# A change to a kernel

A Trainium2 kernel in raw Bass. Each change is traced through the code before it is run; then its result is given, and at the end why.

## The inputs

From the reference program:

~~~python
kernel_name = 'mk_decoder_postln_d1_seqx_r4_c090d8'
~~~

The reference program's inputs, by name, type and shape:

~~~text
x: float32 [4, 512, 512]
ctx_2048: float32 [4, 64, 512]
L0_attn_Wq: float32 [512, 512]
L0_attn_Wk: float32 [512, 512]
L0_attn_Wv: float32 [512, 512]
L0_attn_Wo: float32 [512, 512]
L0_xattn_ln_w: float32 [512]
L0_xattn_ln_b: float32 [512]
L0_xattn_wq: float32 [2048, 512]
L0_xattn_wq_scale: float32 []
L0_xattn_q_in_scale: float32 [512]
L0_xattn_wqx: float32 [2048, 512]
L0_xattn_wqx_scale: float32 []
L0_xattn_qx_in_scale: float32 [512]
L0_xattn_wk: float32 [1024, 512]
L0_xattn_wk_scale: float32 []
L0_xattn_k_in_scale: float32 [512]
L0_xattn_wv: float32 [1024, 512]
L0_xattn_wv_scale: float32 []
L0_xattn_v_in_scale: float32 [512]
L0_xattn_w_kv_x: float32 [2048, 512]
L0_xattn_qln_w: float32 [128]
L0_xattn_qln_b: float32 [128]
L0_xattn_kln_w: float32 [128]
L0_xattn_kln_b: float32 [128]
L0_xattn_qxln_w: float32 [128]
L0_xattn_qxln_b: float32 [128]
L0_xattn_kxln_w: float32 [128]
L0_xattn_kxln_b: float32 [128]
L0_xattn_wproj: float32 [512, 4096]
L0_xattn_proj_w_scale: float32 []
L0_xattn_proj_in_scale: float32 []
L0_xattn_proj_smooth: float32 [4096]
L0_ffn_w_gate_up: float32 [4096, 512]
L0_ffn_w_down: float32 [512, 2048]
~~~

## The kernel

This version passes the check below. Parts that the changes do not touch are left out, as marked.

~~~python
from contextlib import ExitStack
import concourse.bass as bass
from concourse import mybir
F32 = mybir.dt.float32
F16 = mybir.dt.float16
BF16 = mybir.dt.bfloat16
U16 = mybir.dt.uint16
ALU = mybir.AluOpType
ACT = mybir.ActivationFunctionType
AX = mybir.AxisListType
RADD = bass.bass_isa.ReduceOp.add
RMAX = bass.bass_isa.ReduceOp.max
P = 128
NB = 4
S = 512
D = 512
KT = D // P
ST = S // P
NG = 8
SC = 64
F = 2048
FT = F // P
EPS = 1e-5
FP8_MAX = 448.0
FP8_TINY = 2.0 ** -6
# ... lines 26 to 33 stand in the diff
class Chain:
    def __init__(self, eng, sem):
        self.eng, self.sem, self.base, self.n = eng, sem, 0, 0
    def do(self, ins):
        ins.then_inc(self.sem, 1)
        self.n += 1
    def sync(self):
        self.eng.wait_ge(self.sem, self.base + self.n)
def build(nc, a, out):
    ctx = ExitStack()
    with ctx:
        def sem(name):
            return ctx.enter_context(nc.semaphore(name))
        def sb(stack, name, shape, dt=F32):
            return stack.enter_context(nc.sbuf_tensor(name, shape, dt))
        bank = [ctx.enter_context(nc.psum_tensor(f"bank{i}", [P, 512], F32)) for i in range(8)]
        S0, S1, T0, T1, OB, P0, P1, MB = bank
# ... lines 51 to 58 left out
        srel = sb(ctx, "srel", [P, 4, KT])
# ... lines 60 to 70 left out
        smT = sb(ctx, "smT", [P, NG, 4])
        rsT = sb(ctx, "rsT", [P, NG, 4])
# ... lines 73 to 95 left out
        XQ = sb(stageAB, "XQ", [P, 4, KT, NB * S], BF16)
        stA = ExitStack()
        Wq, Wk, Wv, Wo = (sb(stA, f"W{c}", [P, KT, D]) for c in "qkvo")
        xT = sb(stA, "xT", [P, 2, KT, S])
        qm = sb(stA, "qm", [P, ST, D])
        kA = sb(stA, "kA", [P, ST, D])
        vT = sb(stA, "vT", [P, KT, S])
        pA = sb(stA, "pA", [P, KT, D])
        xn = sb(stA, "xn", [P, ST, D])
        xL = sb(stA, "xL", [P, KT, S])
        mxA = sb(stA, "mxA", [P, KT])
        suA = sb(stA, "suA", [P, KT])
# ... lines 108 to 116 stand in the diff
        cT = sb(stB, "cT", [P, KT, NB * SC])
        raw = sb(stB, "raw", [P, D])
        nq = sb(stB, "nq", [P, 2, D])
        KV = sb(stB, "KV", [P, 2, ST, 256])
        kn = sb(stB, "kn", [P, ST, P])
        kxr = sb(stB, "kxr", [P, P])
        VB = sb(stB, "VB", [P, 4, 256])
        kxn = sb(stB, "kxn", [P, P])
        qT = sb(stB, "qT", [P, 4, S])
        kT = sb(stB, "kT", [P, S])
        kxT = sb(stB, "kxT", [P, P])
        pr = sb(stB, "pr", [P, 2, S])
        prT = sb(stB, "prT", [P, 2, ST, 2, P])
        px = sb(stB, "px", [P, ST, 2, SC])
        pxT = sb(stB, "pxT", [P, ST, P])
        nmx = sb(stB, "nmx", [P, ST, 2])
        su = sb(stB, "su", [P, ST, 4])
        ri = sb(stB, "ri", [P, 2])
        xmx = sb(stB, "xmx", [P, ST, 2])
        rix = sb(stB, "rix", [P, ST, 2])
        cq = sb(stB, "cq", [P, 2, D], BF16)
        wa = sb(stB, "wa", [P, (W1 + W2)])
        stB.close()
# ... lines 140 to 156 left out
        bnC = sb(stC, "bnC", [P, 2, 6])
        mvC = sb(stC, "mvC", [P, 2, 2])
        vC = sb(stC, "vC", [P, 2])
        rsC = sb(stC, "rsC", [P, 2])
        padC = sb(stC, "padC", [P, 1])
        stC.close()
        names = """small_loaded x_loaded w_loadedq w_loadedk w_loadedv w_loadedo ctx_loaded
            wst_loaded wkx_loaded wpst_loaded
            ident_set insc_ready hlq_ready insc_max smax_ready gain_ready
            dve_own pool_own
            qA_made kA_made sA_made vA_made mA_made yA_made xA_turned
            qA_out kA_out pA_exp vA_out mA_out xA_out
            maxA_ready pA_scaled yA_added varA_ready rstdA_ready xn_ready xq_ready
            scores_made proj_q_made proj_kv_made kvx_made av_made pt_made qt_made kt_made kxt_made
            xs_made pxt_made out_made
            max_ready exp_done raw_out kv_out kvx_out qt_out kt_out kxt_out ob_out pt_out pxt_out xexp_done
            bn_ready stats_ready nq_ready pr_scaled xs_sub px_scaled cq_ready acc_done
            wh_ready wl_ready wp_ready vx_cleared vx_copied
            abs_loaded abs_made abs_added abs_ready absum_ready tern_scaled tern_int tern_made
            xi_added xi_made xit_made xit_out gu_made silu_done h_made hr_added hb_ready ht_made ht_out dn_made y_ready
            varX_ready varY_ready rstdX_ready rstdY_ready yo_ready""".split()
        s = {n: sem(n) for n in names}
        chunk_loaded = [sem(f"chunk_loaded{i}") for i in range(NCH)]
        out_stored = [sem(f"out_stored{i}") for i in range(2)]
        xt_loaded = [sem(f"xt_loaded{i}") for i in range(2)]
        block = ctx.enter_context(nc.Block())
        TT = NB * NG
        def tern(c):
# ... lines 185 to 190 stand in the diff
        def _(sp):
            def load_xT(b, slot):
                sp.dma_start(xT[:, slot], a["xT"][b].rearrange("(k p) n -> p k n", p=P)).then_inc(xt_loaded[slot], 16)
            load_xT(0, 0)
            sp.dma_start(Wq[:], ktile(a["Wq"])).then_inc(s["w_loadedq"], 16)
            sp.dma_start(Wk[:], ktile(a["Wk"])).then_inc(s["w_loadedk"], 16)
            sp.dma_start(Wv[:], ktile(a["Wv"])).then_inc(s["w_loadedv"], 16)
            for dst, name in ((lnc[:], "lnc"), (insc[:], "insc"), (hln[:], "hln"), (scal[:], "scal"), (smT[:].rearrange("p g c -> p (g c)"), "smooth")):
                sp.dma_start(dst, a[name]).then_inc(s["small_loaded"], 16)
            sp.dma_start(Wo[:], ktile(a["Wo"])).then_inc(s["w_loadedo"], 16)
            for b in range(NB):
                sp.dma_start(x1[:, b * ST:(b + 1) * ST], a["x"][b].rearrange("(t p) n -> p t n", p=P)).then_inc(s["x_loaded"], 16)
            load_xT(1, 1)
            for b in range(2, NB):
                sp.wait_ge(s["vA_made"], ST * (b - 1))
# ... lines 206 to 215 stand in the diff
                sp.dma_start(wkx[:], a["wkvx"][g].rearrange("(k p) n -> p k n", p=P)).then_inc(s["wkx_loaded"], 16)
            def load_out(g):
                if g:
                    sp.wait_ge(s["wp_ready"], g)
                sp.dma_start(wpst[:], a["wproj"][g].rearrange("(k p) n -> p k n", p=P)).then_inc(s["wpst_loaded"], 16)
            def copy_vx(u):
                even, odd = (2 * u) % 4, (2 * u + 1) % 4
                sp.wait_ge(s["kvx_out"], u + 1)
                sp.dma_start(VB[SC:P, even, P:2 * P], VB[0:SC, even, 0:P]).then_inc(s["vx_copied"], 16)
                sp.dma_start(VB[0:SC, odd, 0:P], VB[SC:P, odd, P:2 * P]).then_inc(s["vx_copied"], 16)
            abs1 = a["wgu"].rearrange("(n r) (c w) -> n (r c) w", n=TT, w=W1)
            abs2 = a["wdn"].rearrange("(n r) (c w) -> n (r c) w", n=TT, w=W2)
            def load_abs(n, first=False):
                if not first:
                    sp.wait_ge(s["abs_made"], n)
# ... lines 231 to 242 stand in the diff
                    copy_vx((n + 1) // 2)
                if b == 0 and g + 1 < NG:
# ... lines 245 to 254 stand in the diff
                if c >= NCH:
                    sp.wait_ge(s["tern_int"], c - NCH + 1)
                dst = wch[:, c % NCH, :]
                if c < 8:
                    src = ktile(a["wgu"])[:, c // 2, (c % 2) * F:(c % 2 + 1) * F]
                else:
                    src = ktile(a["wdn"])[:, (c - 8) * 4:(c - 7) * 4, :]
                    dst = dst.rearrange("p (k n) -> p k n", k=4)
                sp.dma_start(dst, src).then_inc(chunk_loaded[c % NCH], 16)
            ov = out.rearrange("b (t p) n -> (b t) p n", p=P)
            sp.wait_ge(s["yo_ready"], 1)
            sp.dma_start(ov[0], yo[:, 0]).then_inc(out_stored[0], 16)
            sp.wait_ge(s["yo_ready"], 2)
            sp.dma_start(ov[1], yo[:, 1]).then_inc(out_stored[1], 16)
            for t2 in range(1, NB * ST // 2):
                for par in range(2):
                    sp.wait_ge(s["yo_ready"], t2 * 2 + (par + 1))
                    sp.dma_start(ov[t2 * 2 + par], yo[:, par]).then_inc(out_stored[par], 16)
            for par in range(2):
                sp.wait_ge(out_stored[par], 16 * NB * ST // 2)
        @block.tensor
        def _(pe):
            mm = nc.tensor.matmul
            def product(dst, lhs, rhs, n=KT):
                for k in range(n):
                    ins = mm(dst, lhs(k), rhs(k), start=(k == 0), stop=(k == n - 1))
# ... lines 281 to 319 left out
                pe.wait_ge(s["mA_out"], KT * b + KT)
                for i in range(ST):
                    product(bank[i][:], lambda f: vT[:, f, i * P:(i + 1) * P], lambda f: qm[:, f, :]).then_inc(s["yA_made"], 1)
            pe.wait_ge(s["ident_set"], 2)
# ... lines 324 to 355 stand in the diff
                    ins = mm(P1[:, 0:256], cT[:, k, (u % 2) * P:(u % 2 + 1) * P], wkx[:, k, :], start=(k == 0), stop=(k == KT - 1))
                ins.then_inc(s["kvx_made"], 1)
            def turn_q(n, j):
                pe.wait_ge(s["nq_ready"], 4 * n + j + 1)
                for h in range(4):
                    ins = nc.tensor.transpose(MB[:, h * P:(h + 1) * P], nq[:, j % 2, h * P:(h + 1) * P], identf[:])
                ins.then_inc(s["qt_made"], 1)
            def turn_k(n):
                pe.wait_ge(s["nq_ready"], 4 * n + 3)
                for t in range(ST):
                    ins = nc.tensor.transpose(MB[:, t * P:(t + 1) * P], kn[:, t, :], identf[:])
                ins.then_inc(s["kt_made"], 1)
            def turn_kx(n):
# ... lines 369 to 371 left out
                nc.tensor.transpose(P1[:, 256:256 + P], kxn[:, :], identf[:]).then_inc(s["kxt_made"], 1)
            def av(T):
# ... lines 374 to 377 left out
                for t in range(ST):
                    mm(OB[:, 0:2 * P], KV[:, n % 2, t, P:2 * P], prT[:, st % 2, t, :, :].rearrange("p h s -> p (h s)"),
# ... lines 380 to 383 left out
                for h in range(2):
                    ins = mm(OB[:, (2 + h) * P:(3 + h) * P], VB[:, n % 4, h * P:(h + 1) * P], pxT[:, st, :], start=True, stop=True)
                ins.then_inc(s["av_made"], 1)
            def project_out(T):
                pe.wait_ge(s["cq_ready"], T + 1)
                for c in range(4):
                    ins = mm(P0[:, :], cq[:, T % 2, c * P:(c + 1) * P], wp[:, c, :], start=(c == 0), stop=(c == 3))
                ins.then_inc(s["out_made"], 1)
            pe.wait_ge(s["xA_out"], KT * NB)
            pe.wait_ge(s["yA_added"], ST * NB)
            pe.wait_ge(s["xq_ready"], KT * (NB - 1))
# ... lines 395 to 407 stand in the diff
                    turn_q(0, j - 1)
            pe.wait_ge(s["qt_out"], 3)
            turn_k(0)
            turn_kx(0)
            def pair(g, b, first, last):
                n = 4 * g + b
                nxt = not (last and b == 3)
                for st in range(ST):
# ... lines 416 to 427 stand in the diff
                        pe.wait_ge(s["pt_out"], 2 * T - 1)
                        for t in range(ST):
                            ins = nc.tensor.transpose(T0[:, t * P:(t + 1) * P], px[:, t, :, :].rearrange("p h c -> p (h c)"), identf[:])
                        ins.then_inc(s["pxt_made"], 1)
                    def next_proj():
# ... lines 433 to 447 stand in the diff
                        project_out(T - 2)
                    for h in range(2):
                        pe.wait_ge(s["pr_scaled"], 2 * T + h + 1)
                        if st == 1 and h == 0:
                            pe.wait_ge(s["pxt_out"], n + 1)
                        elif T:
                            pe.wait_ge(s["pt_out"], 2 * T + (h - 1))
                        for t in range(ST):
# ... lines 456 to 472 stand in the diff
                        if b == 0 and st == 2:
                            pe.wait_ge(s["wp_ready"], g + 1)
                        if T >= 3:
# ... lines 476 to 483 stand in the diff
                                if b == 3:
# ... lines 485 to 491 stand in the diff
                            for h in range(2):
                                ins = mm(MB[:, (t * 2 + h) * SC:(t * 2 + h + 1) * SC], qT[:, 2 + h, t * P:(t + 1) * P],
                                         kxT[:, (b % 2) * SC:(b % 2 + 1) * SC], start=True, stop=True)
# ... lines 495 to 505 stand in the diff
                for b in range(NB):
                    pair(g, b, False, False)
            for b in range(NB):
                pair(NG - 1, b, False, True)
# ... lines 510 to 522 left out
            def gate_up(t, par, first):
                pe.wait_ge(s["xit_out"], t + 1)
                for j in range(4):
                    for half in range(2):
                        dst = bank[(2 * j + half) % 4]
                        if j >= 2 or not first:
                            if half == 0:
# ... lines 530 to 532 left out
                        col = half * F + j * D
                        for k in range(KT):
                            ins = mm(dst[:], xiT[:, par, k, :], wgu[:, k, col:col + D], start=(k == 0), stop=(k == KT - 1))
                        ins.then_inc(s["gu_made"], 1)
            def down(t, first, x_par):
                for u in range(2):
# ... lines 539 to 541 left out
                    half = bank[4 + u][:, :].bitcast(BF16)
                    for c in range(8):
                        ins = nc.tensor.transpose(half[:, c * P:(c + 1) * P], hb[:, (8 * u + c) * P:(8 * u + c + 1) * P], identb[:])
                    ins.then_inc(s["ht_made"], 1)
                if x_par is not None:
# ... lines 547 to 549 left out
                for c in range(FT):
                    if c % 8 == 0:
                        pe.wait_ge(s["ht_out"], 2 * t + c // 8 + 1)
                    ins = mm(bank[6][:], hT[:, c, :], wdn[:, c, :], start=(c == 0), stop=(c == FT - 1))
# ... lines 554 to 561 left out
            def two_tiles(t0, first, last):
                for par in range(2):
                    t = t0 + par
                    if not (last and par == 1):
                        gate_up(t + 1, 1 - par, False)
                    down(t, first and par == 0, None if last else par)
# ... lines 568 to 572 left out
        def _(act):
            act_f = nc.scalar.activation
            def copy(dst, src):
                return act_f(dst, src, ACT.Copy)
            def x_out(b):
                for k in range(KT):
# ... lines 579 to 581 left out
                    act_f(xL[:, k, :], bank[4 + k][:], ACT.Identity, bias=lnc[:, 1, k:k + 1], scale=lnc[:, 0, k:k + 1]).then_inc(s["xA_out"], 1)
            act.wait_ge(s["small_loaded"], 16 * 5)
            for b in range(NB):
# ... lines 585 to 592 left out
                for e in range(KT):
                    act.wait_ge(s["maxA_ready"], KT * b + e + 1)
                    act_f(pA[:, e, :], bank[4 + e][:], ACT.Exp, bias=mxA[:, e:e + 1], scale=0.25, accum_out=suA[:, e:e + 1]).then_inc(s["pA_exp"], 1)
                for f in range(KT):
                    act.wait_ge(s["vA_made"], KT * b + f + 1)
                    copy(vT[:, f, :], bank[f][:]).then_inc(s["vA_out"], 1)
                for f in range(KT):
# ... lines 600 to 612 stand in the diff
                    ins = copy(wp[:, c, :], wpst[:, c, :])
                ins.then_inc(s["wp_ready"], 1)
            def raw_kv(n, j, par):
# ... lines 616 to 618 left out
                copy(raw[:, :], P0[:, :]).then_inc(s["raw_out"], 1)
                kv_copy(n, j, par)
            def kv_copy(n, part, par):
                if KVPART[part]:
                    act.wait_ge(s["proj_kv_made"], 3 * n + part + 1)
                    lo, hi = KVPART[part][0], KVPART[part][-1] + 1
                    copy(KV[:, par, lo:hi, :].rearrange("p t c -> p (t c)"), P1[:, 0:256 * (hi - lo)]).then_inc(s["kv_out"], 1)
            def kvx_out(u):
                act.wait_ge(s["kvx_made"], u + 1)
                copy(kxr[:, :], P1[:, 0:P])
                for half in range(2):
                    lo = half * SC
                    ins = copy(VB[lo:lo + SC, (2 * u + half) % 4, half * P:(half + 1) * P], P1[lo:lo + SC, P:2 * P])
                ins.then_inc(s["kvx_out"], 1)
            def qt_out(n, j):
                act.wait_ge(s["qt_made"], 4 * n + j + 1)
                for c in range(2):
                    ins = act_f(qT[:, 2 * c:2 * c + 2, j * P:(j + 1) * P], MB[:, c * 256:(c + 1) * 256].rearrange("p (h s) -> p h s", h=2),
                                ACT.Identity, scale=hlq[:, 2 * c:2 * c + 1], bias=hlq[:, 2 * c + 1:2 * c + 2])
                ins.then_inc(s["qt_out"], 1)
            def kt_out(n):
                act.wait_ge(s["kt_made"], n + 1)
                act_f(kT[:, :], MB[:, :], ACT.Identity, scale=hln[:, 2:3], bias=hln[:, 3:4]).then_inc(s["kt_out"], 1)
            def kxt_out(u):
                act.wait_ge(s["kxt_made"], u + 1)
                act_f(kxT[:, :], P1[:, 256:256 + P], ACT.Identity, scale=hln[:, 6:7], bias=hln[:, 7:8]).then_inc(s["kxt_out"], 1)
# ... lines 645 to 651 stand in the diff
                raw_kv(0, j, 0)
                if j:
                    qt_out(0, j - 1)
            kt_out(0)
# ... lines 656 to 658 left out
            def sum_abs(g, b, n, first):
# ... lines 660 to 662 left out
                act_f(wa[:, 0:W1], wa[:, 0:W1], ACT.Abs, accum_out=asum[:, b, 0:1])
                act_f(wa[:, W1:W1 + W2], wa[:, W1:W1 + W2], ACT.Abs, accum_out=asum[:, b, 1:2]).then_inc(s["abs_made"], 1)
            def ob_out(T):
# ... lines 666 to 668 left out
                for c in range(4):
                    ins = act_f(yb[:, T % 2, c * P:(c + 1) * P], OB[:, c * P:(c + 1) * P], ACT.Copy, scale=rsT[:, T // 16, c:c + 1])
                ins.then_inc(s["ob_out"], 1)
            def pair(g, b, first, last):
                n = 4 * g + b
                nxt = not (last and b == 3)
                for st in range(ST):
                    T = 4 * n + st
                    for h in range(2):
# ... lines 678 to 680 left out
                        act_f(pr[:, h, :], SB_[h][:], ACT.Exp, bias=nmx[:, st, h:h + 1], accum_out=su[:, st, h:h + 1]).then_inc(s["exp_done"], 1)
                    if st == 1:
                        act.wait_ge(s["pxt_made"], n + 1)
# ... lines 684 to 693 stand in the diff
                        act.wait_ge(s["pt_made"], 2 * T + h + 1)
# ... lines 695 to 707 stand in the diff
                        sum_abs(g, b, n, first)
# ... lines 709 to 716 stand in the diff
                        act.wait_ge(s["xs_sub"], n + 1)
# ... lines 718 to 725 stand in the diff
                for b in range(NB):
                    pair(g, b, False, False)
            for b in range(NB):
                pair(NG - 1, b, False, True)
# ... lines 730 to 735 left out
            def xi_out(t, par):
# ... lines 737 to 739 left out
                act_f(xib[:], xi[:], ACT.Copy, bias=-INT_ROUND).then_inc(s["xi_made"], 1)
            def silu(t, par, j, first=False):
# ... lines 742 to 744 left out
                act_f(hs[:, j % 2, :], bank[(2 * j) % 4][:], ACT.Silu, scale=am2[:, par, 0:1]).then_inc(s["silu_done"], 1)
            def hb_out(t, j, first):
# ... lines 747 to 749 left out
                act_f(hb[:, j * D:(j + 1) * D], hi_[:, j * D:(j + 1) * D], ACT.Copy, bias=-INT_ROUND).then_inc(s["hb_ready"], 1)
# ... lines 751 to 756 left out
            for c in range(12):
                act.wait_ge(s["tern_scaled"], c + 1)
                act_f(tern(c), wch[:, c % NCH, :], ACT.Copy, bias=-INT_ROUND).then_inc(s["tern_int"], 1)
# ... lines 760 to 765 left out
            def two_tiles(t0, first, last):
                for par in range(2):
                    t = t0 + par
                    f = first and par == 0
                    more = not (last and par == 1)
                    for j in range(4):
                        hb_out(t, j, f)
                    for j in range(4):
                        if more:
                            silu(t + 1, 1 - par, j)
                        if j == 2 and not last:
                            xi_out(t + 2, par)
                    h_out(t, f)
                    if not last:
# ... lines 780 to 785 left out
        def _(dve):
            v = nc.vector
            own = Chain(dve, s["dve_own"])
            def fp8_round(src, rscale, dst, done=None):
                own.do(v.tensor_scalar(yb0[:], src, rscale, FP8_MAX, ALU.mult, ALU.min))
# ... lines 791 to 795 left out
                own.do(v.tensor_scalar(yck[:, 0], ymag[:], FP8_TINY, FP8_ROUND, ALU.max, ALU.mult))
# ... lines 797 to 799 left out
                ins = v.tensor_tensor(dst, ysum[:], yck[:, 0], ALU.subtract)
                if done is None:
# ... lines 802 to 806 left out
            own.do(v.tensor_scalar(hlq[:, 0:2], hln[:, 0:2], float(P) ** -0.5, None, ALU.mult))
            own.do(v.tensor_scalar(hlq[:, 2:4], hln[:, 4:6], float(P) ** -0.5, None, ALU.mult))
# ... lines 809 to 812 left out
            for c in range(4):
                ins = v.tensor_scalar(srel[:, c, :], insc[:, c, :], rsmax[:, c:c + 1], None, ALU.mult)
            ins.then_inc(s["insc_ready"], 1)
            for slot, c in ((0, Q), (1, Q), (2, QX), (3, QX), (4, K), (5, K)):
                own.do(v.tensor_tensor(gain[:, slot:slot + 1], scal[:, c:c + 1], smax[:, c:c + 1], ALU.mult))
            own.do(v.memset(gain[:, 6:7], 1.0))
            own.do(v.tensor_tensor(vgain[:], scal[:, V:V + 1], smax[:, V:V + 1], ALU.mult))
            own.do(v.tensor_tensor(pscale[:], scal[:, 4:5], scal[:, 5:6], ALU.mult))
            own.do(v.reciprocal(rsT[:], smT[:]))
            own.sync()
            own.do(v.tensor_tensor(gain2[:], gain[:], gain[:], ALU.mult))
# ... lines 824 to 826 left out
            v.tensor_scalar(geps[:], gain[:], EPS, None, ALU.mult).then_inc(s["hlq_ready"], 1)
            v.tensor_scalar(rsT[:, :, 0:2], rsT[:, :, 0:2], vgain[:, 0:1], None, ALU.mult).then_inc(s["gain_ready"], 1)
            own.sync()
            def quant_x(b, k):
                dve.wait_ge(s["xA_out"], KT * b + k + 1)
                for c in range(4):
                    fp8_round(xL[:, k, :], rinsc[:, c, k:k + 1], XQ[:, c, k, b * S:(b + 1) * S],
                              s["xq_ready"] if c == 3 else None)
            def ln_rows(src, dst, done, each, rows):
# ... lines 836 to 843 left out
                for t in range(ST):
                    ins = v.tensor_scalar(dst(t), src(t), mv[:, t, 0:1], rstd[:, t:t + 1], ALU.subtract, ALU.mult)
# ... lines 846 to 850 left out
            for b in range(NB):
# ... lines 852 to 854 left out
                for e in range(KT):
# ... lines 856 to 858 left out
                    v.tensor_scalar(mxA[:, e:e + 1], riA[:, e:e + 1], -0.25, None, ALU.mult).then_inc(s["maxA_ready"], 1)
                for e in range(KT):
# ... lines 861 to 863 left out
                    v.tensor_scalar(pA[:, e, :], pA[:, e, :], riA[:, e:e + 1], None, ALU.mult).then_inc(s["pA_scaled"], 1)
# ... lines 865 to 868 left out
                    dve.wait_ge(s["yA_made"], ST * b + i + 1)
                    v.tensor_tensor(x1[:, b * ST + i, :], bank[i][:], x1[:, b * ST + i, :], ALU.add).then_inc(s["yA_added"], 1)
                dve.wait_ge(s["yA_added"], ST * b + ST)
# ... lines 872 to 885 stand in the diff
                    v.bn_stats(bnB[:, h, :], raw[:, h * P:(h + 1) * P])
                slots = list(range(4))
                for i, t in enumerate(KVPART[j]):
# ... lines 889 to 901 left out
            def head_norm(n, j, par):
                dve.wait_ge(s["stats_ready"], 4 * n + j + 1)
                if j == 0 and n % 2 == 0:
                    v.tensor_scalar(kxn[:, :], kxr[:, :], mvB[:, 6, 0:1], rdev[:, 6:7], ALU.subtract, ALU.mult)
                for i, t in enumerate(KVPART[j]):
                    v.tensor_scalar(kn[:, t, :], KV[:, par, t, 0:P], mvB[:, 4 + i, 0:1], rdev[:, 4 + i:5 + i], ALU.subtract, ALU.mult)
                for h in range(4):
                    ins = v.tensor_scalar(nq[:, j % 2, h * P:(h + 1) * P], raw[:, h * P:(h + 1) * P], mvB[:, h, 0:1], rdev[:, h:h + 1],
                                          ALU.subtract, ALU.mult)
                ins.then_inc(s["nq_ready"], 1)
            def scale_rows(T, st):
                for h in range(2):
# ... lines 914 to 916 left out
                    v.tensor_scalar(pr[:, h, :], pr[:, h, :], ri[:, h:h + 1], None, ALU.mult).then_inc(s["pr_scaled"], 1)
            def round_terms(T):
# ... lines 919 to 924 left out
                own.do(v.tensor_scalar(yck[:, par], ymag[:], FP8_TINY, FP8_ROUND, ALU.max, ALU.mult))
# ... lines 926 to 930 left out
                v.tensor_tensor(cq[:, par, :], ysum[:], yck[:, par], ALU.subtract).then_inc(s["cq_ready"], 1)
            def accumulate(T, slot):
                dve.wait_ge(s["out_made"], T + 1)
                v.scalar_tensor_tensor(out=x1[:, slot, :], in0=P0[:, :], scalar=pscale[:, 0:1], in1=x1[:, slot, :],
                                       op0=ALU.mult, op1=ALU.add).then_inc(s["acc_done"], 1)
            dve.wait_ge(s["yA_made"], ST * NB)
# ... lines 937 to 943 stand in the diff
                if j < 3:
                    head_norm(0, j, 0)
            def pair(g, b, first, last):
                n = 4 * g + b
                nxt = not (last and b == 3)
                for st in range(ST):
# ... lines 950 to 957 left out
                    elif nxt:
                        head_norm(n + 1, st - 1, (b + 1) % 2)
                    scale_rows(T, st)
                    if nxt and st in (1, 3):
                        head_stats(n + 1, st, (b + 1) % 2)
                    if T:
# ... lines 964 to 974 stand in the diff
                        own.sync()
# ... lines 976 to 983 stand in the diff
                        own.do(v.reciprocal(rix[:], su[:, :, 2:4]))
                        own.sync()
                        v.tensor_tensor(px[:].rearrange("p t h s -> p (t h) s"), px[:].rearrange("p t h s -> p (t h) s"),
                                        rix[:].rearrange("p t h -> p (t h)").unsqueeze(2).to_broadcast([P, 2 * ST, SC]),
                                        ALU.mult).then_inc(s["px_scaled"], 1)
                        if nxt:
# ... lines 990 to 992 left out
            for g in range(1, NG - 1):
                for b in range(NB):
                    pair(g, b, False, False)
            for b in range(NB):
                pair(NG - 1, b, False, True)
            LT = 4 * TT
            dve.wait_ge(s["abs_added"], NG)
# ... lines 1000 to 1004 left out
            own.do(v.tensor_scalar(wsc[:, 0:1], asum3[:, 0:1], 1.0 / (2 * F * D), EPS, ALU.mult, ALU.max))
            own.do(v.tensor_scalar(wsc[:, 1:2], asum3[:, 1:2], 1.0 / (F * D), EPS, ALU.mult, ALU.max))
# ... lines 1007 to 1017 left out
            def scales(par, w, wait=None):
                own.do(v.tensor_scalar(am[:, w, 1:2], am[:, w, 0:1], EPS, 1.0 / 127.0, ALU.max, ALU.mult))
                own.sync()
                own.do(v.reciprocal(am2[:, par, 2 + w:3 + w], am[:, w, 1:2]))
                own.do(v.tensor_scalar(am2[:, par, w:w + 1], am[:, w, 1:2], wsc[:, w:w + 1], None, ALU.mult))
# ... lines 1023 to 1025 left out
            def x_prepare(t, par):
                dve.wait_ge(s["rstdX_ready"], t + 1)
                own.do(v.tensor_scalar(x1[:, t, :], x1[:, t, :], mvC[:, 0, 0:1], rsC[:, 0:1], ALU.subtract, ALU.mult))
# ... lines 1029 to 1035 left out
                v.tensor_scalar(xi[:], x1[:, t, :], am2[:, par, 2:3], INT_ROUND, ALU.mult, ALU.add).then_inc(s["xi_added"], 1)
            def h_make(t, par, j):
                dve.wait_ge(s["gu_made"], 8 * t + 2 * j + 2)
                dve.wait_ge(s["silu_done"], 4 * t + j + 1)
                v.scalar_tensor_tensor(out=hh[:, par, j * D:(j + 1) * D], in0=bank[(2 * j + 1) % 4][:], scalar=am2[:, par, 0:1],
                                       in1=hs[:, j % 2, :], op0=ALU.mult, op1=ALU.mult).then_inc(s["h_made"], 1)
# ... lines 1042 to 1046 left out
            def h_round(t, par, j, first):
                if not first:
                    dve.wait_ge(s["hb_ready"], 4 * t + (j - 3))
                v.tensor_scalar(hi_[:, j * D:(j + 1) * D], hh[:, par, j * D:(j + 1) * D], am2[:, par, 3:4], INT_ROUND,
                                ALU.mult, ALU.add).then_inc(s["hr_added"], 1)
            def y_make(t, par):
                dve.wait_ge(s["dn_made"], t + 1)
                v.scalar_tensor_tensor(out=y[:], in0=bank[6][:], scalar=am2[:, par, 1:2], in1=x1[:, t, :],
                                       op0=ALU.mult, op1=ALU.add).then_inc(s["y_ready"], 1)
                dve.wait_ge(s["y_ready"], t + 1)
                stats(y[:], 1, s["varY_ready"])
            def y_out(t, par, stores):
                dve.wait_ge(s["rstdY_ready"], t + 1)
                if stores is not None:
                    dve.wait_ge(out_stored[par], 16 * stores)
                v.tensor_scalar(yo[:, par], y[:], mvC[:, 1, 0:1], rsC[:, 1:2], ALU.subtract, ALU.mult).then_inc(s["yo_ready"], 1)
            def tern_scale(c):
                w = 0 if c < 8 else 1
                dve.wait_ge(chunk_loaded[c % NCH], 16 * (c // NCH + 1))
                v.tensor_scalar(wch[:, c % NCH, :], wch[:, c % NCH, :], winv[:, w:w + 1], INT_ROUND, ALU.mult, ALU.add).then_inc(s["tern_scaled"], 1)
# ... lines 1067 to 1084 left out
            def two_tiles(turn, first, last):
                for par in range(2):
# ... lines 1087 to 1089 left out
                    more = not (last and par == 1)
# ... lines 1091 to 1095 left out
                    for j in range(4):
                        if more:
                            h_make(t + 1, 1 - par, j)
                        if j == 1 and not last:
# ... lines 1100 to 1103 left out
                    if not last and not (isinstance(t, int) and t + 3 >= NT):
# ... lines 1105 to 1115 left out
        def _(pool):
# ... lines 1117 to 1124 left out
            for i, c in enumerate((32.0, 1.0 / P, EPS, 0.5, -0.5)):
# ... lines 1126 to 1140 left out
            def pair(gr, b, first, last):
                n = 4 * gr + b
                nxt = not (last and b == 3)
                for st in range(ST):
                    T = 4 * n + st
                    if nxt:
# ... lines 1147 to 1156 left out
            for gr in range(1, NG - 1):
                for b in range(NB):
                    pair(gr, b, False, False)
            for b in range(NB):
                pair(NG - 1, b, False, True)
# ... lines 1162 to 1180 left out
def layout(i):
# ... lines 1182 to 1188 left out
    half = NG * 256
    def of(x, g, n):
        return x[g * n:(g + 1) * n]
    return {
# ... lines 1193 to 1202 left out
        "smooth": np.stack([np.concatenate([of(smooth, g, 256), of(smooth[half:], g, 256)]) for g in range(NG)]).reshape(NG * 4, P).T,
        "wcat": np.stack([np.concatenate([of(wq, g, 256), of(wqx, g, 256), of(wk, g, P), of(wv, g, P)]).T for g in range(NG)]),
        "wkvx": np.stack([np.concatenate([of(wkv, g, P), of(wkv[NG * P:], g, P)]).T for g in range(NG)]),
        "wproj": np.stack([np.concatenate([of(wproj, g, 256), of(wproj[half:], g, 256)]) for g in range(NG)]),
# ... lines 1207 to 1209 left out
def kernel(**inputs):
# ... lines 1211 to 1216 left out
    out = nc.dram_tensor("out_rows", (NB, S, D), F32, kind="ExternalOutput").ap()
# ... lines 1218 to 1220 left out
~~~

## The check

Each version is built for the chip and then run in the instruction-level simulator with its race detector on. The run must end, and the outputs must be finite and agree with the reference within bounds. A version can fail by a data race, a semaphore race, a deadlock, NaN or inf, wrong values, a read of memory that it has not written, or a refusal by the build. The simulator fills memory that was never written with NaN and refuses most reads of bytes that still belong to an earlier tile.

## Change 1, to the kernel above

~~~diff
--- before.py
+++ after.py
@@ -26,8 +26,9 @@
 FP8_ROUND = 1.5 * 2.0 ** 4
 INT_ROUND = 1.5 * 2.0 ** 23
 Q, QX, K, V = range(4)
-WCOL = {Q: (0, 256), QX: (256, 512), K: (512, 640), V: (640, 768)}
-NW = 768
+WPART = ((Q,), (QX,), (K, V))
+WCOL = {Q: 0, QX: 256, K: 512, V: 640}
+WIDE = {Q: 256, QX: 256, K: P, V: P}
 W1, W2 = 2 * F * D // (P * NB * NG), F * D // (P * NB * NG)
 NCH = 8
 KVPART = ((0,), (1, 2), (3,), ())
@@ -108,9 +109,11 @@
         riA = sb(stA, "riA", [P, KT])
         stA.close()
         stB = ExitStack()
-        wst = sb(stB, "wst", [P, KT, NW])
-        wh = sb(stB, "wh", [P, KT, NW], F16)
-        wl = sb(stB, "wl", [P, KT, NW], F16)
+        wst = sb(stB, "wst", [P, 2, KT, 256])
+        whq = sb(stB, "whq", [P, 2, KT, 512], F16)
+        wlq = sb(stB, "wlq", [P, 2, KT, 512], F16)
+        whk = sb(stB, "whk", [P, KT, 256], F16)
+        wlk = sb(stB, "wlk", [P, KT, 256], F16)
         wpst = sb(stB, "wpst", [P, 4, D])
         wp = sb(stB, "wp", [P, 4, D], BF16)
         wkx = sb(stB, "wkx", [P, KT, 256])
@@ -185,6 +188,15 @@
             if c < 8:
                 return wgu[:, c // 2, (c % 2) * F:(c % 2 + 1) * F]
             return wdn[:, (c - 8) * 4:(c - 7) * 4, :].rearrange("p k n -> p (k n)")
+        def split_weights(g, c, k):
+            if c in (K, V):
+                lo = WCOL[c] - WCOL[K]
+                return whk[:, k, lo:lo + P], wlk[:, k, lo:lo + P]
+            lo = WCOL[c]
+            return whq[:, g % 2, k, lo:lo + 256], wlq[:, g % 2, k, lo:lo + 256]
+        def staged(part, c, k):
+            lo = WCOL[c] - WCOL[WPART[part % 3][0]]
+            return wst[:, part % 2, k, lo:lo + WIDE[c]]
         def ktile(ap):
             return ap.rearrange("(k p) n -> p k n", p=P)
         @block.sync
@@ -206,10 +218,11 @@
                 load_xT(b, b % 2)
             sp.wait_ge(s["yA_made"], ST * NB)
             sp.dma_start(cT[:], ktile(a["ctxT"])).then_inc(s["ctx_loaded"], 16)
-            def load_proj(g):
-                if g:
-                    sp.wait_ge(s["wl_ready"], 4 * g)
-                sp.dma_start(wst[:], a["wcat"][g].rearrange("(k p) n -> p k n", p=P)).then_inc(s["wst_loaded"], 16)
+            def load_proj(part):
+                if part >= 2:
+                    sp.wait_ge(s["wl_ready"], 2 * (part - 1))
+                lo = WCOL[WPART[part % 3][0]]
+                sp.dma_start(wst[:, part % 2], ktile(a["wcat"][part // 3])[:, :, lo:lo + 256]).then_inc(s["wst_loaded"], 16)
             def load_context(g):
                 if g:
                     sp.wait_ge(s["kvx_made"], 2 * g)
@@ -231,12 +244,15 @@
                 sp.dma_start(wa[:, 0:W1], abs1[n]).then_inc(s["abs_loaded"], 16)
                 sp.dma_start(wa[:, W1:W1 + W2], abs2[n]).then_inc(s["abs_loaded"], 16)
             load_proj(0)
+            load_proj(1)
             load_context(0)
+            load_proj(2)
             load_out(0)
             copy_vx(0)
             sp.wait_ge(s["xq_ready"], KT * NB)
             load_abs(0, True)
-            load_proj(1)
+            load_proj(3)
+            load_proj(4)
             for n in range(TT):
                 g, b = n // NB, n % NB
                 if b % 2 and n + 1 < TT:
@@ -245,10 +261,10 @@
                     load_out(g + 1)
                 if b == 1 and g + 1 < NG:
                     load_context(g + 1)
-                if b == 3 and g + 2 < NG:
-                    load_proj(g + 2)
                 if n + 1 < TT:
                     load_abs(n + 1)
+                if b < 3 and 3 * (g + 1) + b + 2 < 3 * NG:
+                    load_proj(3 * (g + 1) + b + 2)
             sp.wait_ge(s["proj_q_made"], 4 * TT)
             sp.wait_ge(s["proj_kv_made"], 3 * TT)
             for c in range(12):
@@ -324,32 +340,31 @@
             for b in range(NB):
                 stage_a(b, b % 2, b == 0)
             turn_xn(NB - 1)
-            def project(dst, c, j, b):
-                lo, hi = WCOL[c]
+            def project(dst, c, n, j):
+                b = n % NB
                 for k in range(KT):
-                    for m, w in enumerate((wh, wl)):
-                        ins = mm(dst, XQ[:, c, k, b * S + j * P:b * S + (j + 1) * P], w[:, k, lo:hi],
+                    for m, w in enumerate(split_weights(n // NB, c, k)):
+                        ins = mm(dst, XQ[:, c, k, b * S + j * P:b * S + (j + 1) * P], w,
                                  start=(k == 0 and m == 0), stop=(k == KT - 1 and m == 1))
                 return ins
-            def proj_q(n, j, b, weights=None):
-                for c in (Q, QX):
-                    lo, hi = WCOL[c]
-                    if weights is not None:
-                        pe.wait_ge(s["wl_ready"], weights + (3 if c == Q else 4))
-                    ins = project(P0[:, lo:hi], c, j, b)
+            def proj_q(n, j):
+                for i, c in enumerate((Q, QX)):
+                    if n % NB == 0 and j == 0:
+                        pe.wait_ge(s["wl_ready"], 6 * (n // NB) + 2 * (i + 1))
+                    ins = project(P0[:, 256 * i:256 * i + 256], c, n, j)
                 ins.then_inc(s["proj_q_made"], 1)
-            def proj_kv(n, part, b, weights=None):
+            def proj_kv(n, part):
                 if 3 * n + part:
                     pe.wait_ge(s["kv_out"], 3 * n + part)
-                if weights is not None:
-                    pe.wait_ge(s["wl_ready"], weights + 2)
+                if n % NB == 0 and part == 0:
+                    pe.wait_ge(s["wl_ready"], 6 * (n // NB) + 6)
                 if part == 0:
                     pe.wait_ge(s["kvx_out"], n // 2 + 1)
                     if n >= 2:
                         pe.wait_ge(s["kxt_out"], (n - 1) // 2 + 1)
                 for i, j in enumerate(KVPART[part]):
                     for c, lo in ((K, 0), (V, P)):
-                        ins = project(P1[:, 256 * i + lo:256 * i + lo + P], c, j, b)
+                        ins = project(P1[:, 256 * i + lo:256 * i + lo + P], c, n, j)
                 ins.then_inc(s["proj_kv_made"], 1)
             def kvx(u):
                 for k in range(KT):
@@ -395,13 +410,12 @@
             pe.wait_ge(s["ctx_loaded"], 16)
             pe.wait_ge(s["wkx_loaded"], 16)
             kvx(0)
-            pe.wait_ge(s["wl_ready"], 4)
             for j in range(4):
                 if j:
                     pe.wait_ge(s["raw_out"], j)
                 if j < 3:
-                    proj_kv(0, j, 0)
-                proj_q(0, j, 0)
+                    proj_kv(0, j)
+                proj_q(0, j)
                 if j:
                     if j > 1:
                         pe.wait_ge(s["qt_out"], j - 1)
@@ -416,12 +430,11 @@
                     T = 4 * n + st
                     if st == 0:
                         pe.wait_ge(s["kt_out"], n + 1)
-                        pe.wait_ge(s["qt_out"], 4 * n + 3)
                     for h in range(2):
                         if T:
                             pe.wait_ge(s["exp_done"], 2 * T + (h - 1))
-                        if st == 3 and h == 0:
-                            pe.wait_ge(s["qt_out"], 4 * n + 4)
+                        if h == 0:
+                            pe.wait_ge(s["qt_out"], 4 * n + st + 1)
                         mm(SB_[h][:], qT[:, h, st * P:(st + 1) * P], kT[:, :], start=True, stop=True).then_inc(s["scores_made"], 1)
                     if st == 1:
                         pe.wait_ge(s["px_scaled"], n + 1)
@@ -433,15 +446,18 @@
                         if T >= 3:
                             pe.wait_ge(s["acc_done"], T - 2)
                         if st < 3:
-                            proj_kv(n + 1, st, (b + 1) % 4)
+                            proj_kv(n + 1, st)
                         pe.wait_ge(s["raw_out"], 4 * n + 4 + st)
-                        proj_q(n + 1, st, (b + 1) % 4)
+                        proj_q(n + 1, st)
                     if nxt and st in (1, 3):
                         next_proj()
                     if T:
                         av(T - 1)
                     if nxt and st == 2:
                         next_proj()
+                    if nxt and st == 3:
+                        pe.wait_ge(s["qt_out"], 4 * n + 4 + 2)
+                        turn_k(n + 1)
                     if st == 0 and T >= 2:
                         pe.wait_ge(s["acc_done"], T - 2)
                         pe.wait_ge(s["raw_out"], 4 * n + 4)
@@ -456,17 +472,14 @@
                             ins = nc.tensor.transpose(TB_[h][:, t * P:(t + 1) * P], pr[:, h, t * P:(t + 1) * P], identf[:])
                         ins.then_inc(s["pt_made"], 1)
                         if h == 0 and st == 0:
-                            pe.wait_ge(s["kt_out"], n + 1)
+                            pe.wait_ge(s["qt_out"], 4 * n + 3)
                             turn_q(n, 3)
-                        if h == 0 and st and nxt:
+                        if h == 0 and st in (1, 2) and nxt:
                             if st == 1:
                                 pe.wait_ge(s["xs_sub"], n + 1)
                             else:
-                                pe.wait_ge(s["qt_out"], 4 * n + 4 + st - 1)
+                                pe.wait_ge(s["qt_out"], 4 * n + 4 + 1)
                             turn_q(n + 1, st - 1)
-                        if h == 1 and st == 3 and nxt:
-                            pe.wait_ge(s["qt_out"], 4 * n + 4 + 3)
-                            turn_k(n + 1)
                     if st == 2 and nxt and b % 2:
                         turn_kx(n + 1)
                     if st and T >= 2:
@@ -476,8 +489,10 @@
                             pe.wait_ge(s["acc_done"], T - 2)
                         pe.wait_ge(s["raw_out"], 4 * n + 4 + (st + 1 if nxt else 0))
                         project_out(T - 2)
+                    if st == 3 and nxt:
+                        pe.wait_ge(s["kt_out"], n + 2)
+                        turn_q(n + 1, 2)
                     if st == 0:
-                        weights = 4 * g + 4 if b == 3 else None
                         if nxt:
                             if b % 2:
                                 pe.wait_ge(s["kv_out"], 3 * n + 3)
@@ -485,7 +500,7 @@
                                     pe.wait_ge(s["wkx_loaded"], 16 * g + 32)
                                 kvx((n + 1) // 2)
                             else:
-                                proj_kv(n + 1, 0, (b + 1) % 4)
+                                proj_kv(n + 1, 0)
                         pe.wait_ge(s["qt_out"], 4 * n + 4)
                         pe.wait_ge(s["kxt_out"], n // 2 + 1)
                         for t in range(ST):
@@ -495,11 +510,11 @@
                         ins.then_inc(s["xs_made"], 1)
                         if nxt:
                             if b % 2:
-                                proj_kv(n + 1, 0, (b + 1) % 4, weights)
+                                proj_kv(n + 1, 0)
                             if T >= 2:
                                 pe.wait_ge(s["acc_done"], T - 1)
                             pe.wait_ge(s["raw_out"], 4 * n + 4)
-                            proj_q(n + 1, 0, (b + 1) % 4, weights)
+                            proj_q(n + 1, 0)
             for b in range(NB):
                 pair(0, b, True, False)
             for g in range(1, NG - 1):
@@ -600,13 +615,12 @@
                     act.wait_ge(s["mA_made"], KT * b + f + 1)
                     copy(qm[:, f, :], bank[4 + f][:]).then_inc(s["mA_out"], 1)
             x_out(NB - 1)
-            def split_high(g, parts):
-                act.wait_ge(s["wst_loaded"], 16 * g + 16)
-                for c in parts:
-                    lo, hi = WCOL[c]
-                    for k in range(KT):
-                        ins = act_f(wh[:, k, lo:hi], wst[:, k, lo:hi], ACT.Copy, scale=srel[:, c, k:k + 1])
-                    ins.then_inc(s["wh_ready"], 1)
+            def split_high(part, ks):
+                act.wait_ge(s["wst_loaded"], 16 * part + 16)
+                for c in WPART[part % 3]:
+                    for k in ks:
+                        ins = act_f(split_weights(part // 3, c, k)[0], staged(part, c, k), ACT.Copy, scale=srel[:, c, k:k + 1])
+                ins.then_inc(s["wh_ready"], 1)
             def rows_proj(g):
                 act.wait_ge(s["wpst_loaded"], 16 * g + 16)
                 for c in range(4):
@@ -645,7 +659,9 @@
             act.wait_ge(s["yA_made"], ST * NB)
             act.wait_ge(s["hlq_ready"], 1)
             act.wait_ge(s["insc_ready"], 1)
-            split_high(0, (K, V, Q, QX))
+            for part in range(3):
+                split_high(part, (0, 1))
+                split_high(part, (2, 3))
             act.wait_ge(s["vx_cleared"], 1)
             kvx_out(0)
             for j in range(4):
@@ -684,10 +700,10 @@
                         copy(pxT[:, :, :].rearrange("p t s -> p (t s)"), T0[:, :]).then_inc(s["pxt_out"], 1)
                     if nxt and st in (1, 3):
                         raw_kv(n + 1, st, (b + 1) % 2)
-                        if st == 3 and b == 2 and not last:
-                            split_high(g + 1, (K, V))
                     if T:
                         ob_out(T - 1)
+                    if nxt and st == 3:
+                        kt_out(n + 1)
                     if nxt and st == 2:
                         raw_kv(n + 1, st, (b + 1) % 2)
                     for h in range(2):
@@ -695,13 +711,12 @@
                         if h == 0 and T >= 2:
                             act.wait_ge(s["av_made"], T - 1)
                         copy(prT[:, st % 2, :, h, :], TB_[h][:].rearrange("p (t s) -> p t s", t=ST)).then_inc(s["pt_out"], 1)
-                        if h == 0:
-                            if st == 0:
-                                qt_out(n, 3)
-                            elif nxt:
-                                qt_out(n + 1, st - 1)
+                        if h == 0 and st == 0:
+                            qt_out(n, 3)
+                        if h == 0 and st in (1, 2) and nxt:
+                            qt_out(n + 1, st - 1)
                         if h == 1 and st == 3 and nxt:
-                            kt_out(n + 1)
+                            qt_out(n + 1, 2)
                     if st == 2:
                         if nxt and b % 2:
                             kxt_out((n + 1) // 2)
@@ -709,8 +724,8 @@
                     if b == 0 and st == 1 and not first:
                         act.wait_ge(s["out_made"], T - 1)
                         rows_proj(g)
-                    if st == 0 and b == 3 and not last:
-                        split_high(g + 1, (QX,))
+                    if b < 3 and not last and st in (2, 3):
+                        split_high(3 * (g + 1) + b, (0, 1) if st == 2 else (2, 3))
                     if st == 0:
                         if nxt and b % 2:
                             kvx_out((n + 1) // 2)
@@ -718,8 +733,6 @@
                         act_f(px[:, :, :, :], px[:, :, :, :], ACT.Exp).then_inc(s["xexp_done"], 1)
                         if nxt:
                             raw_kv(n + 1, 0, (b + 1) % 2)
-                    if st == 3 and b == 2 and not last:
-                        split_high(g + 1, (Q,))
             for b in range(NB):
                 pair(0, b, True, False)
             for g in range(1, NG - 1):
@@ -872,14 +885,14 @@
                 ln_rows(lambda t: x1[:, b * ST + t, :], lambda t: x1[:, b * ST + t, :], None, False, 2 * b + 1)
                 own.sync()
                 ln_rows(lambda t: x1[:, b * ST + t, :], lambda t: xn[:, t, :], s["xn_ready"], True, 2 * b + 2)
-            def split_low(g, parts):
-                for c in parts:
-                    lo, hi = WCOL[c]
-                    dve.wait_ge(s["wh_ready"], 4 * g + {K: 1, V: 2, Q: 3, QX: 4}[c])
-                    for k in range(KT):
-                        ins = v.scalar_tensor_tensor(out=wl[:, k, lo:hi], in0=wst[:, k, lo:hi], scalar=srel[:, c, k:k + 1],
-                                                     in1=wh[:, k, lo:hi], op0=ALU.mult, op1=ALU.subtract)
-                    ins.then_inc(s["wl_ready"], 1)
+            def split_low(part, half):
+                dve.wait_ge(s["wh_ready"], 2 * part + half + 1)
+                for c in WPART[part % 3]:
+                    for k in (2 * half, 2 * half + 1):
+                        wh, wl = split_weights(part // 3, c, k)
+                        ins = v.scalar_tensor_tensor(out=wl, in0=staged(part, c, k), scalar=srel[:, c, k:k + 1],
+                                                     in1=wh, op0=ALU.mult, op1=ALU.subtract)
+                ins.then_inc(s["wl_ready"], 1)
             def head_stats(n, j, par):
                 dve.wait_ge(s["raw_out"], 4 * n + j + 1)
                 for h in range(4):
@@ -937,7 +950,9 @@
             dve.wait_ge(s["wh_ready"], 1)
             own.do(v.memset(mvB[:], 0.0))
             own.sync()
-            split_low(0, (K, V, Q, QX))
+            for part in range(3):
+                split_low(part, 0)
+                split_low(part, 1)
             for j in range(4):
                 quant_x(NB - 1, j)
                 head_stats(0, j, 0)
@@ -964,11 +979,11 @@
                         round_terms(T - 1)
                     if nxt and st == 2:
                         head_stats(n + 1, st, (b + 1) % 2)
+                    if b < 3 and not last and st in (2, 3):
+                        split_low(3 * (g + 1) + b, st - 2)
                     if st == 0:
                         if T >= 2:
                             accumulate(T - 2, (4 * b - 2) % 16)
-                        if b == 3 and not last:
-                            split_low(g + 1, (K, V, Q))
                         dve.wait_ge(s["xs_made"], n + 1)
                         xs = MB[:, :].rearrange("p (t h s) -> p t h s", h=2, t=ST)
                         own.do(v.tensor_reduce(xmx[:, :, :], xs, AX.X, ALU.max))
@@ -976,8 +991,6 @@
                         v.tensor_tensor(px[:].rearrange("p t h s -> p (t h) s"), MB[:, :].rearrange("p (u s) -> p u s", s=SC),
                                         xmx[:].rearrange("p t h -> p (t h)").unsqueeze(2).to_broadcast([P, 2 * ST, SC]),
                                         ALU.subtract).then_inc(s["xs_sub"], 1)
-                        if b == 3 and not last:
-                            split_low(g + 1, (QX,))
                         dve.wait_ge(s["xexp_done"], n + 1)
                         own.do(v.tensor_reduce(su[:, :, 2:4], px[:, :, :, :], AX.X, ALU.add))
                         own.sync()
~~~

### Trace

**Step 1. The diff, in order.**
- Constants: `WCOL` becomes starts, with new `WPART` (three parts per group) and `WIDE`; `NW` goes.
- Buffers: `wst` becomes [P,2,KT,256]; `wh`/`wl` become `whq`/`wlq` (two slots) and `whk`/`wlk` (one slot).
- Helpers `split_weights` and `staged`.
- SP: `load_proj(part)`, semaphores `wl_ready`, `wst_loaded`; the order of the first loads and of the loads in the `n` loop.
- PE: `project`, `proj_q`, `proj_kv` with new `wl_ready` counts; prologue; `qt_out` waits; `turn_k` and `turn_q(n+1, 2)` move (bank MB).
- ACT: `split_high(part, ks)`, `wh_ready` counts; `kt_out` and `qt_out` move.
- DVE: `split_low(part, half)`, new places.

**Step 2. Space and aliasing.**
Before, `wst`+`wh`+`wl` take 12288+6144+6144 = 24576 B per partition. After, 8192+8192+8192+2048+2048 = 28672 B, a growth of 4096 B. `stB` then ends at 103104 B relative to its start, after `XQ` with 65536 B. The persistent buffers stand in lines 51 to 95, left out, so the total cannot be formed.

Does the shift create a new overlap with stage A? `xL` lies at relative 90112 to 98304, and `quant_x(NB - 1, j)` reads it during the prologue. It now lies under the end of `prT`, under `px`, `pxT`, `nmx`, `su`, `ri`, `xmx`, `rix` and the start of `cq`. ACT writes `su` in `pair(0)` after scores, and the score maxima come out of PSUM. GpSimd cannot read PSUM, and DVE reaches its pair code only after the prologue loop with `quant_x(NB - 1, 3)`. The wait before that exp is in lines left out, but the printed `bias=nmx` makes it depend on the maxima. `prT` follows `pr_scaled`, also DVE. `wa` moves to 100032, past the end of stage A at 98384. No new overlap fault appears in the printed lines.

**Step 3. Weight slots against readers.**
Take g=0. Part 3 (Q of group 1) is split at b=0, st 2 and 3, into `whq[:, 1]`; group 0 reads slot 0. At g=1, b=0, part 6 goes to slot 0. Its last reader was `proj_q(3, 3)`, in pair n=2 at st 3, whose `raw_out` copy ACT made long before. That is ordered.

`whk` has one slot. Part 5 (K, V of group 1) is split at n=2, st=2. Its last group-0 reader is `proj_kv(3, 2)`, issued by PE in that same st=2. ACT runs `raw_kv(3, 2, ...)` first, and `kv_copy` has `act.wait_ge(s["proj_kv_made"], 3 * n + part + 1)`, here 12, before `split_high(5, (0, 1))`. DVE's write of `wlk` follows `wh_ready` 2*5+0+1 = 11. Both are ordered behind the reader.

**Step 4. Counts of `wl_ready` and `wh_ready`.**
Each part adds 2 to both. Group 0 ends at 6. `proj_kv(0, 0)` waits for 6; `proj_q(0, 0)` waits 2 and 4. For group 1, `proj_kv(4, 0)` waits 12 and `proj_q(4, 0)` waits 8 and 10; parts 3 to 5 are split by n=2, and the projection is issued in n=3. The last group needs 48, and 24 parts give 48. The counts agree.

**Step 5. Moved transposes.**
At st=3 PE issues `turn_k(n + 1)` after `qt_out` 4n+6, which ACT reached at st=2, and `nq_ready` 4n+7, which `head_norm(n+1, 2)` gives at DVE's st=3 before `scale_rows`. ACT runs `ob_out(T-1)` first, and `av(T-1)` is earlier on PE, so nothing circles. `turn_q(n + 1, 2)` waits `kt_out` n+2, so MB is free. At the next st=0, `turn_q(n, 3)` waits `qt_out` 4n+3, the copy of that third block, so MB is free again. The scores need block st only, matched by `4 * n + st + 1`. The `qT` blocks overwritten at st=1, 2 and 3 belong to finished score rows, and the cross scores were read before `xs_sub`. No fault here.

**Step 6. SP progress.**
The prologue order is parts 0 and 1, context, part 2 (waits `wl_ready` 2), `load_out(0)`, `copy_vx(0)` (waits `kvx_out` 1). ACT splits part 0 with no help from SP beyond part 0, and DVE answers with `wl_ready` 2. In the loop, at n=0, `load_proj(5)` waits `wl_ready` 8, i.e. part 3, split in pair 0. The neighbouring `load_abs(n + 1)` waits `abs_made` 1, also from pair 0. No cycle is seen.

**Step 7. Can the wait on `wst_loaded` be met by the wrong DMA?**
`load_proj` is

`if part >= 2: sp.wait_ge(s["wl_ready"], 2 * (part - 1))`

followed by a DMA with `.then_inc(s["wst_loaded"], 16)`. Parts 0 and 1 take no wait. SP therefore issues DMA 0 into `wst[:, 0]` and DMA 1 into `wst[:, 1]` back to back, both on the one semaphore. ACT then runs `act.wait_ge(s["wst_loaded"], 16 * part + 16)`, which for part 0 is 16.

The Trainium skill's page "DMA: Bandwidth & Descriptors" says that a DMA's 16 is made of separate increments by engines that finish independently, and that two DMAs in flight sharing one semaphore can pass a wait before the first has fully landed. Here twelve increments from DMA 0 and four from DMA 1 make 16 while a quarter of slot 0 is still missing. Being both on the SP queue does not help, since that page says completion is not FIFO per issuing engine.

Does any printed line order DMA 1 behind DMA 0? The only waits before it are `yA_made` and those of stage A; none names `wst_loaded`. The intermediate value 16 is waited for, not only the sum 32, so the hazard stands.

**Step 8. Is it confined to the prologue, and was it present before?**
Part p waits `wl_ready` 2(p-1), which proves parts up to p-2 were consumed, not that p-1 landed. `load_proj(3)` waits 4, while part 2 may still be in flight, so the fault recurs. The old `load_proj(g)` waited `wl_ready` 4*g, so the previous load was fully consumed first and only one was in flight. The printed loads counted by `xt_loaded` and `chunk_loaded` have a semaphore per slot, and so have the stores counted by `out_stored`; `small_loaded` is waited for at its full 16 * 5.

**Step 9. Weighing.**
Slots, counts, MB use and progress hold. Space is open because the persistent buffers are not shown; the growth is 4096 B. The first fault expected is the wait of `split_high(0, (0, 1))` for `wst_loaded` 16, which increments of two unordered DMAs can meet. It exists on every schedule as an unordered pair of increments, and an early read of `wst` would only be its consequence. The forecast is that the race detector reports a semaphore race on `wst_loaded`.

Verdict before the run: it fails with a semaphore race (chance of passing: 7 in 100).

### Result

The version failed with a semaphore race.

~~~text
SemaphoreRace: Activation (I-12793) waits for semaphore $107 wst_loaded >= 16, which can be met by SP (I-73) (incremented it to 16) and also by SP (I-74) (incremented it to 32): on hardware the wait may pass after either.
~~~

## Trying a fix

Step 7 of the trace found this fault: `I-73` and `I-74` are SP's loads of parts 0 and 1, raising `wst_loaded` to 16 and 32, and the Activation wait for 16 is that of `split_high(0, (0, 1))`. Step 8 adds later parts; one semaphore per slot of `wst` cures both.

~~~diff
--- before.py
+++ after.py
@@ -165,5 +165,5 @@
         stC.close()
         names = """small_loaded x_loaded w_loadedq w_loadedk w_loadedv w_loadedo ctx_loaded
-            wst_loaded wkx_loaded wpst_loaded
+            wkx_loaded wpst_loaded
             ident_set insc_ready hlq_ready insc_max smax_ready gain_ready
             dve_own pool_own
@@ -182,4 +182,5 @@
         chunk_loaded = [sem(f"chunk_loaded{i}") for i in range(NCH)]
         out_stored = [sem(f"out_stored{i}") for i in range(2)]
+        wst_loaded = [sem(f"wst_loaded{i}") for i in range(2)]
         xt_loaded = [sem(f"xt_loaded{i}") for i in range(2)]
         block = ctx.enter_context(nc.Block())
@@ -223,5 +224,5 @@
                     sp.wait_ge(s["wl_ready"], 2 * (part - 1))
                 lo = WCOL[WPART[part % 3][0]]
-                sp.dma_start(wst[:, part % 2], ktile(a["wcat"][part // 3])[:, :, lo:lo + 256]).then_inc(s["wst_loaded"], 16)
+                sp.dma_start(wst[:, part % 2], ktile(a["wcat"][part // 3])[:, :, lo:lo + 256]).then_inc(wst_loaded[part % 2], 16)
             def load_context(g):
                 if g:
@@ -617,5 +618,5 @@
             x_out(NB - 1)
             def split_high(part, ks):
-                act.wait_ge(s["wst_loaded"], 16 * part + 16)
+                act.wait_ge(wst_loaded[part % 2], 16 * (part // 2) + 16)
                 for c in WPART[part % 3]:
                     for k in ks:
~~~

Part p waits for `16 * (p // 2) + 16` on its slot's semaphore. The next load of that slot, part p + 2, waits for `wl_ready` 2 * (p + 1), which follows both reads of part p, so its increment comes after the wait. Only one semaphore is added and no buffer grows. The remaining risk is a second fault in the moved transposes or in left-out lines, which the first report hid; the printed counts and order show none. Chance of passing: 87 in 100.

The patched version passed the check.

The pass confirms that one semaphore per slot removes the reported race, and no second fault shows in the simulator; the patched version was not run on a chip. It cures the fault. The two slots, the schedule and the overlap of loads stay, and no order is added. The printed lines show no other place to mend.

## Why change 1 failed

The rule is on the Trainium skill's DMA page: two DMAs in flight that share a semaphore may together meet a wait meant for the first. Before the change, `sp.wait_ge(s["wl_ready"], 4 * g)` held each load until the previous one had been consumed.

A chip can be harmed: the page reports stale partitions from this pattern, and ACT could split `wst[:, 0]` before all of it landed. The harm itself was not run.

The trace in hindsight. The forecast before the run of change 1 was right. Step 7 decided it. Step 8 rightly held that the hazard recurs and showed why the old guard excluded it, but its example is false.

Step 8 says that part 2 may still be in flight at `load_proj(3)`. Before that load SP has waited in `copy_vx(0)` for `kvx_out` 1, which ACT gives only after `split_high` of parts 0 to 2, and ACT's wait for 48 can be met only when all three loads have landed. The hazard recurs instead at `load_proj(4)`: it waits for `wl_ready` 6, which parts 0 to 2 already supply, so parts 3 and 4 can be in flight together.

Step 2 left the total space open because the persistent buffers are not printed, and its `nmx` argument leaned on a wait in left-out lines. The patched version keeps the same buffers and schedule, so its pass settles the space and shows no fault of slots, counts or progress in the simulator. The trace named no second fault.

To carry over. When a single-buffered load becomes double-buffered, check whether the guard now allows two DMAs in flight on one semaphore while a reader waits for an intermediate count. If it does, give each slot in flight its own semaphore, or issue the later load only after the earlier one has landed or that wait has passed.
